# Bounding the row scatters and result puts in flight on the Pool DMA queue

A Trainium2 kernel in raw Bass, reviewed for correctness before it was run.

## The reference

~~~python
import numpy as np
import jax
import jax.numpy as jnp
def _softmax(x, axis=-1):
    return jax.nn.softmax(x, axis=axis)
def _gelu(x):
    return jax.nn.gelu(x, approximate=True)
def _silu(x):
    return jax.nn.silu(x)
def _sigmoid(x):
    return jax.nn.sigmoid(x)
def _layernorm(x, axis=-1, eps=1e-05):
    m = jnp.mean(x, axis=axis, keepdims=True)
    v = jnp.var(x, axis=axis, keepdims=True)
    return (x - m) / jnp.sqrt(v + eps)
def _scatter_add(tgt, idx, src, axis=0):
    return tgt.at[idx].add(src)
def _segment_sum(src, seg, n):
    return jax.ops.segment_sum(src, seg, n)
kernel_name = 'mk_seq_postln_d1_jaxref_r8_3d1109'
def setup_inputs(seed: int=0):
    np.random.seed(seed)
    _w = jnp.asarray
    def _L0_attn_setup():
        import jax, jax.numpy as jnp
        import numpy as np
        NUM_HEADS = 16
        CHUNK = 64
        RMS_EPS = 1.1920928955078125e-07
        def _forward(x, w_in, w_out):
            B, S, D = x.shape
            H, hd, C = (NUM_HEADS, D // NUM_HEADS, CHUNK)
            proj = x @ w_in.T
            q, k, v, a, g = jnp.split(proj, 5, axis=-1)
            rs = lambda t: t.reshape(B, S, H, hd)
            q, k, v, a, g = map(rs, (q, k, v, a, g))
            q = q * jax.lax.rsqrt(jnp.mean(q * q, axis=-1, keepdims=True) + RMS_EPS)
            k = jnp.tanh(k)
            a = jnp.clip(jax.nn.sigmoid(a + 2.0), 0.6, 0.9995)
            u = k * v
            NC = S // C
            a_r = a.reshape(B, NC, C, H, hd).transpose(1, 0, 2, 3, 4)
            u_r = u.reshape(B, NC, C, H, hd).transpose(1, 0, 2, 3, 4)
            def step(state, au):
                a_c, u_c = au
                prefix = jnp.cumprod(a_c, axis=1)
                acc = jnp.cumsum(u_c / jnp.maximum(prefix, 1e-06), axis=1)
                states = prefix * (state[:, None] + acc)
                return (states[:, -1], states)
            state0 = jnp.zeros((B, H, hd), dtype=jnp.float32)
            _, mem = jax.lax.scan(step, state0, (a_r, u_r))
            memory = mem.transpose(1, 0, 2, 3, 4).reshape(B, S, H, hd)
            gate = jax.nn.sigmoid(g)
            y = gate * (q * memory) + (1.0 - gate) * v
            return y.reshape(B, S, D) @ w_out.T
        key = jax.random.key(seed)
        k1, k2, k3 = jax.random.split(key, 3)
        B, S, D = (2, 512, 256)
        x = jax.random.normal(k1, (B, S, D), dtype=jnp.float32)
        w_in = jax.random.normal(k2, (5 * D, D), dtype=jnp.float32) * 0.02
        w_out = jax.random.normal(k3, (D, D), dtype=jnp.float32) * 0.02
        return {'x': x, 'w_in': w_in, 'w_out': w_out}
    _L0_attn_in = _L0_attn_setup()
    def _L0_ffn_setup():
        import jax, jax.numpy as jnp
        import numpy as np
        B, S, H = (2, 64, 256)
        E, I, K = (64, 176, 6)
        NS = 2
        SH_I = I * NS
        key = jax.random.key(seed)
        ks = jax.random.split(key, 6)
        s = 0.02
        return {'hidden_states': jax.random.normal(ks[0], (B, S, H), jnp.float32), 'gate_w': jax.random.normal(ks[1], (E, H), jnp.float32) * s, 'experts_w1': jax.random.normal(ks[2], (E, I, H), jnp.float32) * s, 'experts_w2': jax.random.normal(ks[3], (E, H, I), jnp.float32) * s, 'shared_gate_up': jax.random.normal(ks[4], (2 * SH_I, H), jnp.float32) * s, 'shared_down': jax.random.normal(ks[5], (H, SH_I), jnp.float32) * s}
    _L0_ffn_in = _L0_ffn_setup()
    _d = {'L0_attn_x': _L0_attn_in['x'], 'L0_attn_w_in': _L0_attn_in['w_in'], 'L0_attn_w_out': _L0_attn_in['w_out'], 'L0_ffn_gate_w': _L0_ffn_in['gate_w'], 'L0_ffn_experts_w1': _L0_ffn_in['experts_w1'], 'L0_ffn_experts_w2': _L0_ffn_in['experts_w2'], 'L0_ffn_shared_gate_up': _L0_ffn_in['shared_gate_up'], 'L0_ffn_shared_down': _L0_ffn_in['shared_down']}
    _x0 = _d['L0_attn_x']
    _d['L0_attn_x'] = jax.random.normal(jax.random.fold_in(jax.random.key(seed), 1), (4, 256, 256), dtype=_x0.dtype)
    del _x0
    return _d
def reference(L0_attn_x, L0_attn_w_in, L0_attn_w_out, L0_ffn_gate_w, L0_ffn_experts_w1, L0_ffn_experts_w2, L0_ffn_shared_gate_up, L0_ffn_shared_down):
    def _L0_attn_ref(x, w_in, w_out):
        import jax, jax.numpy as jnp
        import numpy as np
        NUM_HEADS = 16
        CHUNK = 64
        RMS_EPS = 1.1920928955078125e-07
        def _forward(x, w_in, w_out):
            B, S, D = x.shape
            H, hd, C = (NUM_HEADS, D // NUM_HEADS, CHUNK)
            proj = x @ w_in.T
            q, k, v, a, g = jnp.split(proj, 5, axis=-1)
            rs = lambda t: t.reshape(B, S, H, hd)
            q, k, v, a, g = map(rs, (q, k, v, a, g))
            q = q * jax.lax.rsqrt(jnp.mean(q * q, axis=-1, keepdims=True) + RMS_EPS)
            k = jnp.tanh(k)
            a = jnp.clip(jax.nn.sigmoid(a + 2.0), 0.6, 0.9995)
            u = k * v
            NC = S // C
            a_r = a.reshape(B, NC, C, H, hd).transpose(1, 0, 2, 3, 4)
            u_r = u.reshape(B, NC, C, H, hd).transpose(1, 0, 2, 3, 4)
            def step(state, au):
                a_c, u_c = au
                prefix = jnp.cumprod(a_c, axis=1)
                acc = jnp.cumsum(u_c / jnp.maximum(prefix, 1e-06), axis=1)
                states = prefix * (state[:, None] + acc)
                return (states[:, -1], states)
            state0 = jnp.zeros((B, H, hd), dtype=jnp.float32)
            _, mem = jax.lax.scan(step, state0, (a_r, u_r))
            memory = mem.transpose(1, 0, 2, 3, 4).reshape(B, S, H, hd)
            gate = jax.nn.sigmoid(g)
            y = gate * (q * memory) + (1.0 - gate) * v
            return y.reshape(B, S, D) @ w_out.T
        return _forward(x, w_in, w_out)
    def _L0_ffn_ref(hidden_states, gate_w, experts_w1, experts_w2, shared_gate_up, shared_down):
        import jax, jax.numpy as jnp
        import numpy as np
        B, S, H = (2, 64, 256)
        E, I, K = (64, 176, 6)
        NS = 2
        SH_I = I * NS
        orig_shape = hidden_states.shape
        x = hidden_states.reshape(-1, orig_shape[-1])
        router_logits = x @ gate_w.T
        probs = jax.nn.softmax(router_logits, axis=-1)
        topk_w, topk_idx = jax.lax.top_k(probs, K)
        topk_w = topk_w / jnp.sum(topk_w, axis=-1, keepdims=True)
        combine = jnp.sum(jax.nn.one_hot(topk_idx, E, dtype=x.dtype) * topk_w[..., None], axis=1)
        h = jax.nn.silu(jnp.einsum('th,eih->tei', x, experts_w1))
        y = jnp.einsum('tei,ehi->teh', h, experts_w2)
        routed_out = jnp.einsum('teh,te->th', y, combine)
        gu = x @ shared_gate_up.T
        g, u = jnp.split(gu, 2, axis=-1)
        shared_out = jax.nn.silu(g) * u @ shared_down.T
        return (routed_out + shared_out).reshape(orig_shape)
    x = L0_attn_x
    x = _layernorm(x + _L0_attn_ref(x, L0_attn_w_in, L0_attn_w_out), axis=-1)
    x = _layernorm(x + _L0_ffn_ref(x, L0_ffn_gate_w, L0_ffn_experts_w1, L0_ffn_experts_w2, L0_ffn_shared_gate_up, L0_ffn_shared_down), axis=-1)
    return x
_drawn_inputs = setup_inputs
def setup_inputs(seed=0):
    import zlib
    import numpy as np
    out = dict(_drawn_inputs(seed))
    spreads = {}
    factors = {'L0_ffn_gate_w': 3.082,
     'L0_ffn_experts_w1': 2.815,
     'L0_ffn_experts_w2': 2.81,
     'L0_ffn_shared_gate_up': 2.845,
     'L0_ffn_shared_down': 2.843}
    for name, (base, spread) in spreads.items():
        noise = np.random.default_rng([zlib.crc32(name.encode()), seed]).standard_normal(out[name].shape)
        drawn = base * np.exp(spread * noise) if base else spread * noise
        out[name] = jnp.asarray(drawn.astype(out[name].dtype))
    for name, factor in factors.items():
        out[name] = (out[name] * factor).astype(out[name].dtype)
    return out
~~~

## The kernel before

This version passed the check below.

Parts that the change does not touch are left out, as marked.

~~~python
from contextlib import ExitStack
import concourse.bass as bass
from concourse import mybir
P = 128
F32 = mybir.dt.float32
BF16 = mybir.dt.bfloat16
U32 = mybir.dt.uint32
I32 = mybir.dt.int32
ALU = mybir.AluOpType
ACT = mybir.ActivationFunctionType
AX_X = mybir.AxisListType.X
B, S, D = 4, 256, 256
T = B * S
TT = T // P
TB = S // P
DC = D // P
HEADS, HD, CHUNK = 16, 16, 64
E, I, K = 64, 176, 6
IH = I // 2
SI = 2 * I
SM = [128, 128, 96]
UNITS = [(n, b * S, (b + 1) * S) for b in range(B) for n in range(3)]
RMS_EPS, LN_EPS = 1.1920928955078125e-07, 1e-5
W = DC * S
LANE = 2 * HEADS
PMIN, PMAX = 1e-6, 1e6
XC, XV, XI, XS, XW = D, D + E, D + E + 8, D + E + 14, D + E + 16
TOP = 2 * E * P
MISS = 8192.0
CHOSEN = 1024.0
BIG = 3.0e38
U = 8
UP = U // 2
WP = 12
GROUPS = [1, 1] + [2] * 13 + [1] * 4
IA, IB = P, I - P
ODD = 64
HP = 2 * P + P
G = 4
ONE, ALL = 16, 16 * TT
NEAR = [1, 2, 4, 6]
NEAR_END = 10
FIELD = 4
EARLY = 2
C_ID, C_TRI, C_ONE = 0, 128, 256
C_BASE = 384
C_OWN = C_BASE + E
C_IDS = C_OWN + E
C_HS = C_IDS + TT * 8
C_HX = C_HS + DC * LANE
C_TWO, C_EPS, C_RMS = C_HX + 2 * P, C_HX + 2 * P + 1, C_HX + 2 * P + 2
C_NEAR = C_HX + 2 * P + 4
C_FIELD = C_NEAR + 4
C_END = C_FIELD + 4
KQ, KK, KV, KA, KG = 0, 1, 2, 3, 4
BK, BV, BA, BG = 1, 2, 3, 4
QIN = (0, 6, 7, 4)
QOUT = (0, 0, 6, 4)
def build(nc, x_tok, x_t, w_in, w_out, gate, w1, w2, gu, down, const, out):
    rows_dram = nc.dram_tensor("slot_rows", [E * P, XW], F32).ap()
    part_dram = nc.dram_tensor("part_rows", [T * K, D], F32).ap()
    with ExitStack() as ctx:
        def sb(name, shape, dt=F32):
            return ctx.enter_context(nc.sbuf_tensor(name, shape, dt))
        def sem(name):
            return ctx.enter_context(nc.semaphore(name))
        bank = [ctx.enter_context(nc.psum_tensor(f"bank{i}", [P, 512], F32)) for i in range(8)]
# ... lines 68 to 114 left out
        TD = TT * D
# ... lines 116 to 134 left out
        far_n = sb("far_n", [16, 1], I32)
        near_c = sb("near_c", [16, len(NEAR)])
        near_s = sb("near_s", [16, 1])
        near_n = sb("near_n", [16, 1], I32)
# ... lines 139 to 141 left out
        ident = cst[:, C_ID:C_ID + P]
        x_loaded = [sem(f"x_loaded{b}") for b in range(B)]
        k_loaded = [sem(f"k_loaded{i}") for i in range(5)]
        loaded = [sem(f"loaded{i}") for i in range(8)]
        LX, LWOUT, LGATE, LGU, LDN, LCST, LDN2, LX0 = range(8)
        warm = sem("warm")
        zero_ready = sem("zero_ready")
        rows_zeroed = sem("rows_zeroed")
        tri_ready = sem("tri_ready")
        q_ready = sem("q_ready")
        q_squared = sem("q_squared")
        q_copied = sem("q_copied")
        sumsq_ready = sem("sumsq_ready")
        msq_ready = sem("msq_ready")
        rsq_ready = sem("rsq_ready")
        qscale_ready = sem("qscale_ready")
        qn_ready = sem("qn_ready")
        a_made = sem("a_made")
        k_made = sem("k_made")
        v_made = sem("v_made")
        g_made = sem("g_made")
        a_kept = sem("a_kept")
        k_kept = sem("k_kept")
        v_kept = sem("v_kept")
        g_kept = sem("g_kept")
        kv_ready = sem("kv_ready")
        gated_q_ready = sem("gated_q_ready")
        gated_v_ready = sem("gated_v_ready")
        y_ready = sem("y_ready")
        attn_ready = sem("attn_ready")
        attn_used = sem("attn_used")
        var_ready = sem("var_ready")
        rstd_ready = sem("rstd_ready")
        x1_ready = sem("x1_ready")
        x1t_ready = sem("x1t_ready")
        x1t_copied = sem("x1t_copied")
        logit_ready = sem("logit_ready")
        ntop_ready = sem("ntop_ready")
        exp_ready = sem("exp_ready")
        mask_ready = sem("mask_ready")
        rank_ready = sem("rank_ready")
        rank_used = sem("rank_used")
        slot_ready = sem("slot_ready")
        scattered = [sem(f"scattered{k}") for k in range(6)]
        sh_gu_ready = sem("sh_gu_ready")
        sh_silu_ready = sem("sh_silu_ready")
        sh_h_ready = sem("sh_h_ready")
        sh_y_ready = sem("sh_y_ready")
        sh_y_used = sem("sh_y_used")
        cnt_ready = sem("cnt_ready")
        meta_ready = sem("meta_ready")
        ends_ready = sem("ends_ready")
        ends_turned = sem("ends_turned")
        far_known = sem("far_known")
        near_known = sem("near_known")
        put_issued = sem("put_issued")
        landed = sem("landed")
        w_ready = [sem(f"w_ready{u}") for u in range(WP)]
        xg_ready = [sem(f"xg_ready{u}") for u in range(UP)]
        put = [sem(f"put{u}") for u in range(U)]
        found_ready = sem("found_ready")
        xt_ready = sem("xt_ready")
        xt_copied = sem("xt_copied")
        h_ready = sem("h_ready")
        silu_ready = sem("silu_ready")
        ymm_ready = sem("ymm_ready")
        y_copied = sem("y_copied")
        routed_done = sem("routed_done")
        over_zero = sem("over_zero")
        over_zidx = sem("over_zidx")
        over_loaded = sem("over_loaded")
        over_h = sem("over_h")
        over_silu = sem("over_silu")
        over_ymm = sem("over_ymm")
        over_added = sem("over_added")
        over_step = sem("over_step")
        sp_turn = sem("sp_turn")
        parts_loaded = [sem(f"parts_loaded{i}") for i in range(7)]
        parts_used = sem("parts_used")
        fvar_ready = sem("fvar_ready")
        fstd_ready = sem("fstd_ready")
        scale_ready = sem("scale_ready")
        fin_ready = sem("fin_ready")
        fin_last = sem("fin_last")
        out_stored = sem("out_stored")
        dstep = sem("dstep")
        block = ctx.enter_context(nc.Block())
        @block.sync
        def _(sp):
            for kind in (KA, KK, KQ, KV, KG):
                sp.dma_start(win[:, kind], w_in[kind].rearrange("p (c n) -> p c n", c=DC)).then_inc(k_loaded[kind], 16)
                if kind == KK:
                    sp.dma_start(cst[:], const).then_inc(loaded[LCST], 16)
            tokens = x_tok.rearrange("(t p) d -> p t d", p=P)
            sp.dma_start(wout[:], w_out.rearrange("(c p) n -> p c n", p=P)).then_inc(loaded[LWOUT], 16)
            sp.dma_start(xtok[:, 0:TB], tokens[:, 0:TB]).then_inc(loaded[LX0], 16)
            sp.dma_start(gatew[:], gate.rearrange("(c p) n -> p c n", p=P)).then_inc(loaded[LGATE], 16)
            sp.wait_ge(zero_ready, 1)
            sp.dma_start(rows_dram.rearrange("(p n u) w -> p n (u w)", p=P, u=U),
                         xg[:].rearrange("p u w -> p (u w)")[:, None, :].broadcast_to([P, E // U, U * XW])
                         ).then_inc(rows_zeroed, 16)
            sp.dma_start(xtok[:, TB:TT], tokens[:, TB:TT]).then_inc(loaded[LX], 16)
            sp.dma_start(guw[:], gu.rearrange("(c p) n -> p c n", p=P)).then_inc(loaded[LGU], 16)
            sp.dma_start(downw[:, 0:2, :], down[0:2 * P].rearrange("(c p) n -> p c n", p=P)).then_inc(loaded[LDN], 16)
            sp.dma_start(downw[0:SM[2], 2, :], down[2 * P:SI]).then_inc(loaded[LDN2], 16)
            def load_weights(j):
                sp.dma_start(w1r[j % WP], w1[j * P:(j + 1) * P, :]).then_inc(w_ready[j % WP], 16)
                sp.dma_start(w2r[j % WP], w2[j * P:(j + 1) * P, :]).then_inc(w_ready[j % WP], 16)
            def load_rows(j):
                u = 2 * j % U
                sp.dma_start(xg[:, u:u + 2, :], rows_dram[2 * j * P:2 * (j + 1) * P, :].rearrange("(n p) w -> p n w", p=P)
                             ).then_inc(xg_ready[j % UP], 16)
            for j in range(WP - 2):
                if j == WP - 4:
                    for made in (a_made, k_made, v_made, g_made):
                        sp.wait_ge(made, B)
                load_weights(j)
            need = {}
            def load_need(k):
                lowest = sum(1 << FIELD * g for g in range(len(NEAR)))
                word = sp.value_load(near_n[8 + k:9 + k, 0:1], min_val=lowest, max_val=lowest * (ALL // ONE))
                for g in range(len(NEAR)):
                    field = word << FIELD if g == 0 else word >> FIELD * (g - 1)
                    need[k, g] = sp.to_reg(field & (15 * ONE))
            def wait_slots(j):
                if j == 0:
                    sp.wait_ge(near_known, 1)
                    load_need(2)
                    load_need(3)
                    for k in range(2):
                        sp.wait_ge(scattered[k], ALL)
                if j == 2:
                    load_need(4)
                    load_need(5)
                if j in NEAR:
                    for k in range(2, min(2 * j + 2, K)):
                        sp.wait_ge(scattered[k], need[k, NEAR.index(j)])
                if j == NEAR_END:
                    for k in range(2, K):
                        sp.wait_ge(scattered[k], ALL)
            for j in range(UP):
                wait_slots(j)
                load_rows(j)
            for j in range(UP, E // 2):
                sp.wait_ge(xt_ready, j - UP + 1)
                sp.wait_ge(found_ready, (2 * (j - UP) + 1) // G + 1)
                wait_slots(j)
                load_rows(j)
                if WP - 2 <= j + 2 < E // 2:
                    if j + 2 < WP:
                        sp.wait_ge(sh_y_used, TT)
                    else:
                        sp.wait_ge(ymm_ready, j + 2 - WP + 1)
                    load_weights(j + 2)
            sp.wait_ge(meta_ready, 1)
            over = sp.value_load(meta[0:1, 0:1], min_val=0, max_val=1)
            with sp.If(over > 0):
                sp.wait_ge(ymm_ready, E // 2)
                with sp.Fori(0, E // 2) as n:
                    sp.dma_start(w1r[0], w1[bass.ds(n * P, P), :]).then_inc(over_loaded, 16)
                    sp.dma_start(w2r[0], w2[bass.ds(n * P, P), :]).then_inc(over_loaded, 16)
                    sp.wait_ge(over_ymm, 2 * TT * n + 2 * TT)
                    sp.sem_inc(sp_turn, 1)
                sp.wait_ge(routed_done, 1)
            rows = part_dram.rearrange("(k p t) d -> k p (t d)", k=K, p=P)
            sp.wait_ge(far_known, 1)
            sp.wait_ge(ymm_ready, E // 2 - WP + 4)
            for k in range(K):
                if k < EARLY:
                    sp.wait_ge(landed, sp.value_load(far_n[k:k + 1, 0:1], min_val=1, max_val=E))
                else:
                    for e in range(E - K + k - (U - 1 if k == EARLY else 0), E - K + k + 1):
                        sp.wait_ge(put[e % U], 16 * (e // U + 1))
                if k == K - 1:
                    sp.wait_ge(parts_used, 1)
                for h in range(2 if k == K - 1 else 1):
                    n = TD // 2 if k == K - 1 else TD
                    sp.dma_start(parts[k][:, h * n:(h + 1) * n], rows[k][:, h * n:(h + 1) * n]
                                 ).then_inc(parts_loaded[k + h], 16)
            for t in range(TT):
                if t < TT - 1:
                    sp.wait_ge(fin_ready, t + 1)
                else:
                    sp.wait_ge(fin_last, 1)
                sp.dma_start(out[t * P:(t + 1) * P, :], base[:, t, :]).then_inc(out_stored, 16)
            sp.wait_ge(out_stored, 16 * TT)
        @block.gpsimd
        def _(pool):
            nc.gpsimd.memset(xg[:], 0.0).then_inc(zero_ready, 1)
            last_slot = pool.to_reg(E * P - 1)
            last_row = pool.to_reg(T * K - 1)
            def gates(b):
                i = b % 2
                pool.wait_ge(k_kept, b + 1)
                pool.wait_ge(v_kept, b + 1)
                nc.gpsimd.tensor_tensor(kk[i], kk[i], vv[i], ALU.mult).then_inc(kv_ready, 1)
                pool.wait_ge(g_kept, 2 * b + 2)
                nc.gpsimd.tensor_tensor(og[i], og[i], vv[i], ALU.mult).then_inc(gated_v_ready, 1)
                pool.wait_ge(qn_ready, 1 if b == 0 else B)
                nc.gpsimd.tensor_tensor(gg[i], gg[i], qn[b], ALU.mult).then_inc(gated_q_ready, 1)
            def spread(t, k):
                n = t * K + k
                nc.gpsimd.indirect_dma_start(rows_dram, bass.IndirectOffsetOnAxis(ap=slot[:, n:n + 1], axis=0),
                                             x1[:, t, :], None, bounds_check=last_slot, oob_is_err=False
                                             ).then_inc(scattered[k], 16)
            gates(0)
            gates(1)
            pool.wait_ge(rows_zeroed, 16)
            LOW = 4
            pool.wait_ge(slot_ready, 1)
            for k in range(K):
                spread(0, k)
            for k in range(LOW):
                spread(1, k)
            pool.wait_ge(slot_ready, 2)
            for k in range(LOW):
                spread(2, k)
                spread(3, k)
            for t in (1, 2):
                for k in range(LOW, K):
                    spread(t, k)
            pool.wait_ge(slot_ready, 3)
            for k in range(LOW):
                spread(4, k)
                spread(5, k)
            spread(3, LOW)
            pool.wait_ge(slot_ready, B)
            for k in range(LOW):
                spread(6, k)
                spread(7, k)
            for t in range(4, TT):
                spread(t, LOW)
            for t in range(3, TT):
                spread(t, LOW + 1)
            def put_rows(e):
                pool.wait_ge(found_ready, e // G + 1)
                pool.wait_ge(y_copied, e + 1)
                nc.gpsimd.indirect_dma_start(part_dram, bass.IndirectOffsetOnAxis(ap=rid[:, e:e + 1], axis=0),
                                             ysb[:, e % U, :], None, bounds_check=last_row, oob_is_err=False
                                             ).then_inc(put[e % U], 16)
            for e in range(E):
                put_rows(e)
            pool.sem_inc(put_issued, 1)
            for u in range(U):
                pool.wait_ge(put[u], 16 * (E // U))
            pool.wait_ge(meta_ready, 1)
            over = pool.value_load(meta[0:1, 0:1], min_val=0, max_val=1)
            with pool.If(over > 0):
                pool.wait_ge(over_zidx, 5)
                nc.gpsimd.memset(ysb[:, 0, :], 0.0).then_inc(over_zero, 1)
                pool.wait_ge(over_zero, 1)
                for n in range(TT * K):
                    nc.gpsimd.indirect_dma_start(part_dram, bass.IndirectOffsetOnAxis(ap=over_z[:, n:n + 1], axis=0),
                                                 ysb[:, 0, :], None, bounds_check=T * K - 1, oob_is_err=False
                                                 ).then_inc(over_step, 16)
                pool.wait_ge(over_step, 16 * TT * K)
                pool.wait_ge(over_added, E * (TT + 1))
            pool.sem_inc(routed_done, 1)
        @block.scalar
        def _(act):
            for b in range(B):
                act.dma_start(xT[:, b], x_t[b].rearrange("p (c t) -> p c t", c=DC)).then_inc(x_loaded[b], 16)
            act.wait_ge(warm, 2)
            nc.scalar.activation(fstd[:, 0:1], fstd[:, 1:2], ACT.Sigmoid)
            def square_q(b):
                act.wait_ge(q_copied, b + 1)
                nc.scalar.activation(sq[b], qn[b], ACT.Square).then_inc(q_squared, 1)
            def root_q(r, n):
                act.wait_ge(loaded[LCST], 16)
                act.wait_ge(sumsq_ready, n)
                nc.scalar.activation(msq[r, :], bank[5][r, 0:S], ACT.Sqrt, bias=cst[r, C_RMS:C_RMS + 1]).then_inc(msq_ready, 1)
            def keep_a(b):
                if b >= 2:
                    act.wait_ge(y_ready, b - 1)
                act.wait_ge(a_made, b + 1)
                nc.scalar.activation(av[b % 2][:], bank[BA][:], ACT.Sigmoid, bias=two[:]).then_inc(a_kept, 1)
            def free_kvg(b):
                if b == 1:
                    act.wait_ge(sumsq_ready, B)
                if b >= 2:
                    act.wait_ge(y_ready, b - 1)
            def keep_k(b):
                free_kvg(b)
                act.wait_ge(k_made, b + 1)
                nc.scalar.activation(kk[b % 2][:], bank[BK][:], ACT.Tanh).then_inc(k_kept, 1)
            def keep_v(b):
                free_kvg(b)
                act.wait_ge(v_made, b + 1)
                nc.scalar.activation(vv[b % 2][:], bank[BV][:], ACT.Copy).then_inc(v_kept, 1)
            def keep_g(b):
                free_kvg(b)
                act.wait_ge(g_made, b + 1)
                nc.scalar.activation(gg[b % 2][:], bank[BG][:], ACT.Sigmoid).then_inc(g_kept, 1)
                nc.scalar.activation(og[b % 2][:], bank[BG][:], ACT.Sigmoid, scale=-1.0).then_inc(g_kept, 1)
            def root(b):
                act.wait_ge(var_ready, b + 1)
                if b > 0:
                    act.wait_ge(x1_ready, b)
                nc.scalar.activation(rstd[:], mv[:, :, 1], ACT.Sqrt, bias=cst[:, C_EPS:C_EPS + 1]).then_inc(rstd_ready, 1)
            def keep_x1t(b):
                act.wait_ge(x1t_ready, b + 1)
                nc.scalar.activation(x1T[:, :, b * S:(b + 1) * S],
                                     bank[6][:].rearrange("p (c t) -> p c t", c=DC), ACT.Copy).then_inc(x1t_copied, 1)
            def power(b):
                act.wait_ge(ntop_ready, b + 1)
                for i in range(TB):
                    t = b * TB + i
                    nc.scalar.activation(x1[:, t, XC:XC + E], bank[5][:, i * E:(i + 1) * E], ACT.Exp, bias=ntop[:, i:i + 1])
                    ins = nc.scalar.activation(ex[:, i, :], top[:, i, 0:K], ACT.Exp, bias=ntop[:, i:i + 1],
                                               accum_out=x1[:, t, XS:XS + 1])
                ins.then_inc(exp_ready, 1)
            def shared_gate(n):
                m = SM[n % 3]
                act.wait_ge(sh_gu_ready, 2 * n + 1)
                if n >= 2:
                    act.wait_ge(sh_h_ready, n - 1)
                w = UNITS[n][2] - UNITS[n][1]
                nc.scalar.activation(sg[n % 2][0:m, 0:w], bank[1 + n % 2][0:m, 0:w], ACT.Silu).then_inc(sh_silu_ready, 1)
            keep_a(0)
            keep_k(0)
            square_q(0)
            keep_v(0)
            keep_g(0)
            root_q(slice(0, LANE), 1)
            square_q(1)
            square_q(2)
            square_q(3)
            root_q(slice(0, P), B)
            keep_a(1)
            root(0)
            keep_v(1)
            keep_k(1)
            keep_x1t(0)
            keep_g(1)
            keep_a(2)
            power(0)
            keep_v(2)
            keep_g(2)
            keep_k(2)
            root(1)
            keep_x1t(1)
            keep_v(3)
            power(1)
            keep_k(3)
            keep_a(3)
            keep_g(3)
            root(2)
            shared_gate(0)
            keep_x1t(2)
            shared_gate(1)
            shared_gate(2)
            power(2)
            shared_gate(3)
            shared_gate(4)
            root(3)
            shared_gate(5)
            shared_gate(6)
            keep_x1t(3)
            shared_gate(7)
            power(3)
            shared_gate(8)
            shared_gate(9)
            shared_gate(10)
            shared_gate(11)
            def silu(j):
                act.wait_ge(h_ready, j + 1)
                if j >= UP:
                    act.wait_ge(ymm_ready, j - UP + 1)
                nc.scalar.activation(hT[:, j % UP, 0:HP], bank[2 + j % 2][:, 0:HP], ACT.Silu).then_inc(silu_ready, 1)
            def weigh_y(e):
                act.wait_ge(found_ready, e // G + 1)
                if e >= U:
                    act.wait_ge(put[e % U], 16 * (e // U))
                    act.sem_inc(landed, 1)
                act.wait_ge(ymm_ready, e // 2 + 1)
                nc.scalar.activation(ysb[:, e % U, :], bank[4 + e % 4][:, 0:D], ACT.Copy,
                                     scale=wts[:, e:e + 1]).then_inc(y_copied, 1)
            firsts = [sum(GROUPS[:g]) for g in range(len(GROUPS) + 1)]
            for s in range(1, len(GROUPS) + 2):
                if s <= len(GROUPS):
                    for j in range(firsts[s - 1], firsts[s]):
                        silu(j)
                if s >= 2:
                    for e in range(2 * firsts[s - 2], 2 * firsts[s - 1]):
                        weigh_y(e)
            for u in range(U):
                act.wait_ge(put[u], 16 * (E // U))
                act.sem_inc(landed, 1)
            act.wait_ge(meta_ready, 1)
            over = act.value_load(meta[0:1, 0:1], min_val=0, max_val=1)
            with act.If(over > 0):
                with act.Fori(0, E // 2) as n:
                    for i in range(2):
                        for t in range(TT):
                            act.wait_ge(over_h, 2 * TT * n + i * TT + t + 1)
                            nc.scalar.activation(hT[:, 0, 0:HP], bank[2][:, 0:HP], ACT.Silu).then_inc(over_silu, 1)
            def root_f(g):
                act.wait_ge(fvar_ready, g + 1)
                nc.scalar.activation(fstd[:, g * TB:(g + 1) * TB], fmv[:, g * TB:(g + 1) * TB, 1], ACT.Sqrt,
                                     bias=cst[:, C_EPS:C_EPS + 1]).then_inc(fstd_ready, 1)
            def scale_f(t):
                act.wait_ge(scale_ready, t // TB + 1)
                nc.scalar.activation(base[:, t, :], base[:, t, :], ACT.Identity, bias=fshift[:, t:t + 1],
                                     scale=fstd[:, t:t + 1]).then_inc(fin_ready, 1)
            for g in range(TT // TB):
                root_f(g)
                if g > 0:
                    scale_f(TB * g - 2)
                    scale_f(TB * g - 1)
            scale_f(TT - 2)
        @block.tensor
        def _(pe):
            mm, tp = nc.tensor.matmul, nc.tensor.transpose
            def project(out, kind, b):
                for c2 in range(DC):
                    for c in range(DC):
                        last = mm(out[:, c2 * S:(c2 + 1) * S], win[:, kind, c, c2 * P:(c2 + 1) * P],
                                  xT[:, b, c, :], start=(c == 0), stop=(c == DC - 1))
                return last
            def sum_squares(b):
                pe.wait_ge(q_squared, b + 1)
                for c in range(DC):
                    last = mm(bank[5][b * LANE:(b + 1) * LANE, 0:S],
                              cst[:, C_HS + c * LANE:C_HS + (c + 1) * LANE],
                              sq[b][:, c * S:(c + 1) * S], start=(c == 0), stop=(c == DC - 1))
                last.then_inc(sumsq_ready, 1)
            def spread_scale(b):
                r = slice(b * LANE, (b + 1) * LANE)
                for c in range(DC):
                    last = mm(bank[QOUT[b]][:, c * S:(c + 1) * S], cst[r, C_HX + c * P:C_HX + (c + 1) * P],
                              rsq[r, :], start=True, stop=True)
                last.then_inc(qscale_ready, 1)
            def kind(b, bk, k, kept, made):
                if b == 0:
                    pe.wait_ge(k_loaded[k], 16)
                else:
                    pe.wait_ge(kept, 2 * b if kept is g_kept else b)
                project(bank[bk], k, b).then_inc(made, 1)
            A_KIND, K_KIND = (BA, KA, a_kept, a_made), (BK, KK, k_kept, k_made)
            V_KIND, G_KIND = (BV, KV, v_kept, v_made), (BG, KG, g_kept, g_made)
# ... lines 582 to 765 left out
            def up_first(j):
# ... lines 767 to 769 left out
                if j == 0:
                    pe.wait_ge(meta_ready, 1)
                    pe.wait_ge(sh_h_ready, len(UNITS))
                pe.wait_ge(xt_copied, j + 1)
                for i in range(2):
# ... lines 775 to 790 left out
            def down_rest(j):
# ... lines 792 to 795 left out
                last.then_inc(ymm_ready, 1)
            firsts = [sum(GROUPS[:g]) for g in range(len(GROUPS) + 1)]
            pairs = [range(firsts[g], firsts[g + 1]) for g in range(len(GROUPS))]
            for s in range(len(GROUPS) + 2):
                if s < len(GROUPS) and s != 1:
                    for j in pairs[s]:
                        turn_x(j)
                if 1 <= s <= len(GROUPS):
                    for j in pairs[s - 1]:
                        up_first(j)
                if s >= 2:
# ... lines 807 to 810 left out
                    for j in pairs[s - 2]:
                        down_first(j)
                if 1 <= s <= len(GROUPS):
                    for j in pairs[s - 1]:
                        up_rest(j)
# ... lines 816 to 843 left out
        def _(dve):
# ... lines 845 to 947 left out
            def count_ends():
                dve.wait_ge(ends_turned, 1)
                link(v.tensor_reduce(end[:], bank[0][0:16, 0:P], AX_X, ALU.max))
                link(v.scalar_tensor_tensor(near_c[:], cst[0:16, C_NEAR:C_NEAR + len(NEAR)], end[:],
                                            cst[0:16, C_FIELD:C_FIELD + len(NEAR)], ALU.is_le, ALU.mult))
                link(v.tensor_reduce(near_s[:], near_c[:], AX_X, ALU.add))
                v.tensor_scalar(near_n[:], near_s[:], float(sum(1 << FIELD * g for g in range(len(NEAR)))), None,
                                ALU.add).then_inc(near_known, 1)
                link(v.tensor_scalar(far_c[:], end[:], 1.0 / P, TOP / P + 0.505, ALU.mult, ALU.add))
# ... lines 957 to 1116 left out
def constants():
# ... lines 1118 to 1129 left out
    last = np.array(NEAR[1:] + [NEAR_END]) * 2
    c[:, C_NEAR:C_NEAR + len(NEAR)] = TOP - P * last + 1
    c[:, C_FIELD:C_FIELD + len(NEAR)] = [(ALL // ONE - 1) << FIELD * g for g in range(len(NEAR))]
    c[:, C_EPS] = LN_EPS
    c[:, C_RMS] = RMS_EPS
# ... lines 1135 to 1141 left out
def kernel(**inputs):
# ... lines 1143 to 1168 left out
    aps = [nc.dram_tensor(k, a.shape, F32, kind="ExternalInput").ap() for k, a in arrays.items()]
    out = nc.dram_tensor("out", [T, D], F32, kind="ExternalOutput").ap()
# ... lines 1171 to 1174 left out
~~~

## The change

The Pool engine issues 48 indirect DMAs that scatter token rows into expert slots, then 64 more that put expert results into `part_dram`. The change bounds how many of them are outstanding at once. Before a new scatter, Pool waits for the one issued three places earlier, tracked at build time in the list `sent`. Before put `e`, it waits for put `e - 4`. The existing per-rank `scattered` and per-slot `put` semaphores are reused, so no new semaphore or buffer is needed.

~~~diff
--- before.py
+++ after.py
@@ -338,10 +338,15 @@
                 pool.wait_ge(g_kept, 2 * b + 2)
                 nc.gpsimd.tensor_tensor(og[i], og[i], vv[i], ALU.mult).then_inc(gated_v_ready, 1)
                 pool.wait_ge(qn_ready, 1 if b == 0 else B)
                 nc.gpsimd.tensor_tensor(gg[i], gg[i], qn[b], ALU.mult).then_inc(gated_q_ready, 1)
+            AHEAD, PUTS = 3, 4
+            sent = []
             def spread(t, k):
                 n = t * K + k
+                if len(sent) >= AHEAD and sent[-AHEAD] not in sent[1 - AHEAD:]:
+                    pool.wait_ge(scattered[sent[-AHEAD]], 16 * sent.count(sent[-AHEAD]))
+                sent.append(k)
                 nc.gpsimd.indirect_dma_start(rows_dram, bass.IndirectOffsetOnAxis(ap=slot[:, n:n + 1], axis=0),
                                              x1[:, t, :], None, bounds_check=last_slot, oob_is_err=False
                                              ).then_inc(scattered[k], 16)
             gates(0)
@@ -375,8 +380,10 @@
                 spread(t, LOW + 1)
             def put_rows(e):
                 pool.wait_ge(found_ready, e // G + 1)
                 pool.wait_ge(y_copied, e + 1)
+                if e >= PUTS:
+                    pool.wait_ge(put[(e - PUTS) % U], 16 * ((e - PUTS) // U + 1))
                 nc.gpsimd.indirect_dma_start(part_dram, bass.IndirectOffsetOnAxis(ap=rid[:, e:e + 1], axis=0),
                                              ysb[:, e % U, :], None, bounds_check=last_row, oob_is_err=False
                                              ).then_inc(put[e % U], 16)
             for e in range(E):
~~~

## The check

The check is the build for the chip, then a run in the instruction-level simulator with its race detector on. The run must end, and the outputs must be finite and agree with the reference within bounds. The ways it can end:

A. it passes
B. a data race: two accesses to the same memory (SBUF, PSUM or DRAM) that nothing orders, a PSUM bank conflict among them
C. a semaphore race: a wait that different increments can meet, or an increment or clear that is not ordered with a wait and can change what the wait sees
D. deadlock or hang: instructions wait on each other for ever, whether the build finds the cycle, the simulator stops, or the run times out
E. NaN or inf turns up in an output or on the way
F. wrong values: finite, but they differ from the reference by more than the check allows
G. a read of memory that was never written or still holds another tile's data, or an access out of bounds
H. the build refuses the kernel: no space, an operand or instruction that the hardware rules do not allow, or a check of the builder such as low-precision accumulation
I. the chip stops the program with an error

## The review, before the run

The change adds waits to the Pool program only. No address, shape, dtype, buffer or increment moves. The risks are therefore a wait that can never be met, a wait whose value is ambiguous, and a latent ordering that depended on Pool's speed.

**Scatter waits, ambiguity.** Several DMAs can be in flight on one `scattered[k]`. The Trainium skill's "DMA: Bandwidth & Descriptors" page warns that a partial count on a shared semaphore does not show which transfer landed.
- The guard `sent[-AHEAD] not in sent[1 - AHEAD:]` makes the wait fire only when neither of the last two scatters used that rank.
- `sent.count(...)` therefore equals every scatter issued so far on that semaphore. The wait asks for all of them, so no other mix of increments can meet it.

**Scatter waits, trace.**
- Tile 0: before k=3, `sent=[0,1,2]`, so Pool waits `scattered[0] >= 16`, with one issued.
- `spread(1,3)` waits `scattered[0] >= 32`, with two issued.
- `spread(2,0)` and `spread(3,0)` wait ranks 1 and 2 at 32. `spread(2,1)` waits rank 3 at 32. `spread(3,1)` sees `[0,0,1]` and skips.
- `spread(1,4)` sees `[2,3,3]` and waits rank 2 at 64, with four issued.
- `spread(5,0)` sees `[4,5,0]` and waits rank 4 at 48; tiles 0, 1 and 2 have been issued.
- `spread(7,0)` sees `[3,4,0]` and waits rank 3 at 96, with six issued.
- Tail of four 4s then five 5s: the third 5 sees `[4,5,5]` and waits rank 4 at 128, with all eight issued. The other 5s skip.

Skipping only loosens the bound to slightly more than three in flight. No value exceeds what has been issued.

**Put waits.** Put `e` waits `put[(e - PUTS) % U] >= 16 * ((e - PUTS) // U + 1)`. Put `e-4` has been issued, and the next user of that semaphore, `e+4`, has not. Example: e=4 waits `put[0] >= 16`; e=12 waits `put[0] >= 32`, after puts 0 and 8. The target is the whole issued count each time.

**Deadlock.** Each new wait depends only on DMAs that Pool has already issued, and those need no other engine. Out-of-range rows are dropped with `oob_is_err=False`; SP already waited for `ALL` on these semaphores, so such DMAs deliver their full increment. ACT's `weigh_y(e)` needs put `e-8`, older than Pool's `e-4`, so no cycle forms. Every scatter still precedes every put, so SP's `scattered[k] >= ALL` at `NEAR_END` is reachable.

**SP's partial waits.** `need[k, g]` is a nibble of 1 or 8, giving 16 or 128, and it counts tiles in issue order per rank. That order is unchanged: each rank still goes through tiles 0 to 7. The bounds in `NEAR` cover experts below 4, 8, 12 and 20, which matches `load_rows(j)` up to j=9. A slower Pool cannot expose a missing wait, because the choice depends on expert ids, not on time.

**Reuse of `ysb`, `x1`, `slot` and `rid`.** Existing waits on `put`, `y_copied`, `found_ready` and `slot_ready` stay in place. Extra waits only add ordering.

**`landed` and the `parts` reads.** ACT still increments `landed` after its own `put` waits, in expert order, and it still reaches 64.

**Build.** The values are Python integers of at most 128. `AHEAD`, `PUTS` and `sent` are defined before use. Consecutive waits before an instruction already occur, and Pool already waits on its own DMA semaphores at the end of the puts.

**Numerics and uninitialised reads.** Untouched; `rows_zeroed` still precedes the first scatter.

The place least to be trusted is the repeated-rank guard in `spread`: without it, a wait could ask for scatters newer than the intended one and tighten the bound. Even that would remain deterministic and would finish. A smaller doubt is that slower scatters move the overlap with SP's early row loads, but such overlap already existed under the same waits.

Chances: A 94%, B 1.5%, C 2%, D 1%, E 0.2%, F 0.5%, G 0.3%, H 0.4%, I 0.1%.

Forecast: A

## The result

The version passed the check. It also gave the right result on a Trainium2 chip.

## An earlier try

An earlier version of this change failed with a semaphore race:

~~~text
SemaphoreRace: Pool (I-505) waits for semaphore $155 scattered0 >= 48, which can be met by Pool (I-499) (incremented it to 48) and also by Pool (I-501) (incremented it to 64): on hardware the wait may pass after either.
~~~

From that version to this one:

~~~diff
--- before.py
+++ after.py
@@ -333,25 +333,24 @@
             def gates(b):
                 i = b % 2
                 pool.wait_ge(k_kept, b + 1)
                 pool.wait_ge(v_kept, b + 1)
                 nc.gpsimd.tensor_tensor(kk[i], kk[i], vv[i], ALU.mult).then_inc(kv_ready, 1)
                 pool.wait_ge(g_kept, 2 * b + 2)
                 nc.gpsimd.tensor_tensor(og[i], og[i], vv[i], ALU.mult).then_inc(gated_v_ready, 1)
                 pool.wait_ge(qn_ready, 1 if b == 0 else B)
                 nc.gpsimd.tensor_tensor(gg[i], gg[i], qn[b], ALU.mult).then_inc(gated_q_ready, 1)
-            SPREADS, PUTS = 3, 4
+            AHEAD, PUTS = 3, 4
             sent = []
             def spread(t, k):
                 n = t * K + k
-                if len(sent) >= SPREADS:
-                    ahead = sent[-SPREADS]
-                    pool.wait_ge(scattered[ahead], 16 * sent[:len(sent) - SPREADS + 1].count(ahead))
+                if len(sent) >= AHEAD and sent[-AHEAD] not in sent[1 - AHEAD:]:
+                    pool.wait_ge(scattered[sent[-AHEAD]], 16 * sent.count(sent[-AHEAD]))
                 sent.append(k)
                 nc.gpsimd.indirect_dma_start(rows_dram, bass.IndirectOffsetOnAxis(ap=slot[:, n:n + 1], axis=0),
                                              x1[:, t, :], None, bounds_check=last_slot, oob_is_err=False
                                              ).then_inc(scattered[k], 16)
             gates(0)
             gates(1)
             pool.wait_ge(rows_zeroed, 16)
             LOW = 4
             pool.wait_ge(slot_ready, 1)
~~~

## Which parts matter

Each of these was run through the same check:

- the change without its part at lines 379 to 379 (from `nc.gpsimd.indirect_dma_start(part_dram, bass.IndirectOffsetOnAxis(ap=r`) of the kernel before: passed the check

## Why

The change only adds waits to the Pool program. No data moves differently and no increment changes. The open questions are whether each new wait has one meaning and whether it can be met. The earlier try shows that the first question was the dangerous one.

**Scatter waits.** In the code printed here, only Pool's `spread` increments `scattered[k]`. The wait is `pool.wait_ge(scattered[sent[-AHEAD]], 16 * sent.count(sent[-AHEAD]))`, and `sent` holds every scatter issued so far. The target is therefore the total issued on that semaphore, and any further increment to it comes later in Pool's own program. Only the completion of all of them can meet the wait.

The earlier try counted a slice, `sent[:len(sent) - SPREADS + 1].count(ahead)`. Numbering scatters from 0, tile 0 is 0 to 5, ranks 0 to 3 of tile 1 are 6 to 9, and (2,0), (3,0), (2,1) are 10, 11 and 12.
- Before scatter 13, `spread(3,1)`, the entry three back is scatter 10, of rank 0.
- Rank 0 was issued at 0, 6 and 10 within the slice, so the target was 48.
- Scatter 11 is also rank 0, was already issued, and takes the count to 64.

That matches the message: `scattered0 >= 48` met by the increment to 48 and by the one to 64. The Trainium skill's "DMA: Bandwidth & Descriptors" page gives the reason: two transfers in flight on one semaphore can fill each other's count.

In the passing version the last two entries before scatter 13 are ranks 0 and 1, so the guard `not in sent[1 - AHEAD:]` skips the wait. Before scatter 14, `spread(2,2)`, they are 1 and 1, and Pool waits for rank 0 at 64, with four issued.

The guard and the full count each remove the ambiguity. With the guard, the sliced and the full count are equal. Without it, the full count would still be the total issued, and would only wait for newer scatters too. Either edit alone is not run.

**Put waits.** Put `e` waits for put `e - 4` with target `16 * ((e - PUTS) // U + 1)`. With `U` = 8, the next put on that semaphore, if there is one, is `e + 4`, still ahead in Pool's program, so the target is again the full issued count. A `PUTS` above `U` would name a semaphore that a later put had already used, so the target would fall below what was issued. That is not run. The change without the put wait also passed, and so did the kernel before, so this check does not need the put limit for correctness.

**Progress.** In code order each holder is a DMA that Pool has issued and each waiter is Pool itself, later. ACT's `weigh_y(e)` waits for put `e - 8`, older than Pool's `e - 4`, so no cycle closes. Any dropped out-of-range rows did not keep these DMAs from their full increments: the kernel before already waited for `ALL` on `scattered` and for `16 * (E // U)` on `put`, and passed.

**Existing readers.** SP's waits on `scattered[k]` and `put` are unchanged, and each rank still visits its tiles in the same order. Extra waits can delay Pool and whatever waits on it, but they remove no ordering.

The evidence does not settle whether the limits make the kernel faster, or what depth would be best. It also does not show that any limit was needed.

## On a chip

The right result on a Trainium2 chip is shown, but only as a result, not over all timings. By the skill page on DMA, a semaphore shared by transfers in flight can reach a partial count early; waits that ask for the whole issued count leave no room for that, which rests on the code and that page. What the limits do to time on the chip is not shown.

## The review in hindsight

The forecast was right. The deciding step was to compare each target with the number issued so far: "The wait asks for all of them, so no other mix of increments can meet it." That is exactly the property the earlier try lacked. The trace of `spread(3,1)`, "sees `[0,0,1]` and skips", lands on the spot where that try failed.

Two real flaws remain. The review says the guard makes `sent.count(...)` "therefore" equal every scatter issued on that rank; a count over the whole list equals that with or without the guard.

It also says skipping loosens the bound to "slightly more than three in flight". The tail shows otherwise. The third of the four closing rank-4 scatters waits for rank 3. The fourth and the first two of rank 5 then skip, because rank 4 is still among the last two entries. Four rank-4 and two rank-5 scatters, six in all, may be unfinished before the next wait. This costs no correctness, but it is twice the named depth.

## What to carry to other kernels

When a throttle waits on a semaphore that several DMAs in flight share, compare the target with the number of increments already issued, not with the position of the transfer meant. If more has been issued than the target asks for, another transfer still in flight may be able to meet the wait, as the failed earlier try showed. Ask for the full issued count and check that nothing else can increment the semaphore before the wait passes, or give each transfer in flight its own semaphore. Where a guard skips waits, count the longest run of skips to find the real depth.
